# A change to a kernel

A Trainium2 kernel in Tile for eight cores. Each change is traced through the code before it is run; then its result is given, and at the end why.

## The inputs

From the reference program:

~~~python
kernel_name = 'mk_flamingo_gated_d1_seqx_r4_b91f9f'
~~~

The reference program's inputs, by name, type and shape, before any split over the cores:

~~~text
x: bfloat16 [4, 512, 512]
ctx_2048: bfloat16 [4, 512, 512]
mask_Bx1xS2_ff0: bfloat16 [4, 1, 512]
g_xattn: bfloat16 [1]
g_ffn: bfloat16 [1]
L0_ffn_U: bfloat16 [8, 512, 64]
L0_ffn_V: bfloat16 [8, 64, 512]
L0_ffn_W1: bfloat16 [512, 512]
L0_ffn_b1: bfloat16 [512]
L0_ffn_W2: bfloat16 [512, 8]
L0_ffn_b2: bfloat16 [8]
~~~

## The kernel

This version passes the check below.

~~~python
import numpy as np
from concourse import mybir, bass, bass_isa
from concourse.libnrt import (
    PhysicalAddress,
    get_dma_mask_from_physical,
    logical_to_physical_core_id,
)
from concourse.kernels.custom_comms.operand import DstId, remote_transfer
from concourse.masks import make_identity
BF = mybir.dt.bfloat16
F32 = mybir.dt.float32
U16 = mybir.dt.uint16
ALU = mybir.AluOpType
ACT = mybir.ActivationFunctionType
AX = mybir.AxisListType
ET = mybir.EngineType
RED = bass_isa.ReduceOp
GROUPS = [list(range(8))]
P = 128
def input_shard_spec():
    return {
        "x": (("core_a", "core_b"), "hbm", None),
        "ctx_2048": (("core_a", "core_b"), "hbm", None),
        "mask_Bx1xS2_ff0": (("core_a", "core_b"), None, None),
    }
def route(arm, to):
    dst = logical_to_physical_core_id(arm.logical - arm.logical % 8 + to, arm.node_id_4 & 1, trn_type="TRN2")
    pa = PhysicalAddress.from_phys(dst)
    return DstId(rid=pa.rid, pnc=pa.pnc), get_dma_mask_from_physical(arm.pa.phys, dst)
def into_rank0(arm, ranks):
    me = logical_to_physical_core_id(arm.logical - arm.logical % 8, arm.node_id_4 & 1, trn_type="TRN2")
    n = 0
    for r in ranks:
        src = logical_to_physical_core_id(arm.logical - arm.logical % 8 + r, arm.node_id_4 & 1, trn_type="TRN2")
        n += bin(get_dma_mask_from_physical(src, me)).count("1")
    return n
def kernel(tc, ins, outs):
    nc = tc.nc
    x, ctx, mask = ins["x"], ins["ctx_2048"], ins["mask_Bx1xS2_ff0"]
    U, V, W1, W2 = ins["L0_ffn_U"], ins["L0_ffn_V"], ins["L0_ffn_W1"], ins["L0_ffn_W2"]
    b1, b2, g1, g2 = ins["L0_ffn_b1"], ins["L0_ffn_b2"], ins["g_xattn"], ins["g_ffn"]
    out = outs[0]
    with (
        tc.sbuf_pool(name="const", bufs=1) as cp,
        tc.sbuf_pool(name="work", bufs=1) as wp,
        tc.psum_pool(name="pA", bufs=2) as pA,
        tc.psum_pool(name="pB", bufs=2) as pB,
        tc.psum_pool(name="pC", bufs=3) as pC,
        tc.psum_pool(name="pD", bufs=1) as pD,
    ):
        allc = cp.tile([P, 8, 1], F32, name="allc")
        allx = cp.tile([P, 8, 1], F32, name="allx")
        qpeer = cp.tile([P, 2, 512], BF, name="qpeer")
        big = [cp.tile([P, 8, 256], BF, name="big%d" % t) for t in range(4)]
        with (
            tc.collective(
                replica_groups=GROUPS,
                shared_outs=[allc[:], allx[:], qpeer[:]] + [b[:] for b in big],
                sems=12,
            ) as cc,
            tc.manual_schedule(engines={ET.PE, ET.DVE, ET.Activation, ET.Pool, ET.SP}),
        ):
            xs = cp.tile([P, 2, 512], BF, name="xs")
            cs = cp.tile([P, 2, 512], BF, name="cs")
            w1 = cp.tile([P, 4, 512], BF, name="w1")
            w2 = cp.tile([P, 4, 8], BF, name="w2")
            vs = cp.tile([P, 4, 512], BF, name="vs")
            us = cp.tile([P, 4, 8, 64], BF, name="us")
            b1b = cp.tile([P, 512], BF, name="b1b")
            b2b = cp.tile([P, 8], BF, name="b2b")
            gs = cp.tile([P, 2], BF, name="gs")
            mk = cp.tile([P, 512], BF, name="mk")
            nc.sync.dma_start(out=cs[:], in_=ctx[0, :, :].rearrange("(c p) n -> p c n", p=P))
            nc.scalar.dma_start(out=xs[:], in_=x[0, :, :].rearrange("(t p) d -> p t d", p=P))
            nc.sync.dma_start(out=gs[:, 0:1], in_=g1[:].partition_broadcast(P))
            nc.sync.dma_start(out=gs[:, 1:2], in_=g2[:].partition_broadcast(P))
            nc.sync.dma_start(out=mk[:], in_=mask[0, 0, :].partition_broadcast(P))
            nc.sync.dma_start(out=vs[:], in_=V[:, :, :].rearrange("k r d -> (k r) d").rearrange("(c p) d -> p c d", p=P))
            def load_u(c):
                nc.sync.dma_start(out=us[:, c], in_=U[:, c * P:(c + 1) * P, :].rearrange("k p r -> p k r"))
            load_u(0)
            half = nc.tensor.partition_id() % 2
            warm = cp.tile([P, 8], F32, name="warm")
            nc.vector.memset(warm[:], 0.0)
            nc.scalar.activation(warm[:, 0:1], warm[:, 1:2], ACT.Tanh)
            identf = cp.tile([P, P], F32, name="identf")
            make_identity(nc, identf[:])
            ident = cp.tile([P, P], BF, name="ident")
            nc.gpsimd.tensor_copy(ident[:], identf[:])
            mh = cp.tile([P, 4], F32, name="mh")
            nc.vector.memset(mh[:, 0:2], -0.5)
            nc.vector.memset(mh[:, 2:4], 0.5)
            zz = cp.tile([P, 512], BF, name="zz")
            nc.vector.memset(zz[:], 0.0)
            tg = cp.tile([P, 2], F32, name="tg")
            def dummy(n, dep=None):
                d = pB.tile([P, 512], F32, name="B")
                r = zz[:] if dep is None else dep
                for _ in range(n):
                    nc.tensor.matmul(d[:], lhsT=zz[:, 0:P], rhs=r, start=True, stop=True)
            across = pD.tile([P, 2, P], F32, name="dm")
            spare = wp.tile([P, P], F32, name="spare")
            def over_partitions(i, dst, src):
                nc.tensor.transpose(across[:, i, :], src.broadcast_to([P, P]), identf[:])
                return (
                    lambda: nc.vector.tensor_scalar(spare[:], across[:, i, :], 1.0 / 448, 1e-12 / 448, ALU.mult, ALU.max, accum_out=dst),
                    lambda: nc.vector.reciprocal(dst, dst),
                )
            amc = wp.tile([P, 1], F32, name="amc")
            rmc = wp.tile([P, 1], F32, name="rmc")
            st = wp.tile([P, 6], F32, name="st")
            mv = wp.tile([P, 2], F32, name="mv")
            sx1 = wp.tile([P, 1], F32, name="sx1")
            sq1 = wp.tile([P, 1], F32, name="sq1")
            junk = [wp.tile([P, 512], BF, name="junk%d" % t) for t in range(2)]
            ve0 = wp.tile([P, 2], F32, name="ve0")
            rstd = wp.tile([P, 2], F32, name="rstd")
            nm0 = wp.tile([P, 2], F32, name="nm0")
            nb = wp.tile([P, 2], F32, name="nb")
            xn = [wp.tile([P, 512], F32, name="xn%d" % t) for t in range(2)]
            xT = [pA.tile([P, 4, P], F32, name="A") for t in range(2)]
            ax16 = [wp.tile([P, 512], BF, name="ax16%d" % t) for t in range(2)]
            ac16 = wp.tile([P, 2, 512], BF, name="ac16")
            amt = [wp.tile([P, 1], F32, name="amt%d" % t) for t in range(2)]
            rmx = wp.tile([P, 1], F32, name="rmx")
            sc = [wp.tile([P, 1], F32, name="sc%d" % t) for t in range(2)]
            mt = wp.tile([P, 512], F32, name="mt")
            xb = wp.tile([P, 2, 512], F32, name="xb")
            def scale(allt, s, sem, inc):
                cc.wait_inc(sem, inc, acquire=[allt[:]])
                nc.vector.tensor_reduce(s, allt[:].rearrange("p r f -> p (r f)"), AX.X, ALU.min)
            vT = cp.tile([P, 4, 512], BF, name="vT")
            uf = cp.tile([P, 4, 512], BF, name="uf")
            turned = {}
            def v_turn(c):
                if c % 2 == 0:
                    turned["v", c // 2] = pC.tile([P, 8, P], BF, name="C")
                pt = turned["v", c // 2]
                for j in range(4):
                    nc.tensor.transpose(pt[:, c % 2 * 4 + j, :], vs[:, j, c * P:(c + 1) * P], ident[:])
            def v_copy(i):
                nc.scalar.copy(vT[:, 2 * i:2 * i + 2, :], turned["v", i][:].rearrange("p (c j) q -> p c (j q)", c=2))
            def u_turn(j, pool, name):
                if j % 2 == 0:
                    turned["u", j // 2] = pool.tile([P, 4, 2, P], BF, name=name)
                pt = turned["u", j // 2]
                for c in range(4):
                    nc.tensor.transpose(pt[:, c, j % 2, :], us[:, j, :, :].rearrange("p k r -> p (k r)")[:, c * P:(c + 1) * P], ident[:])
            def u_copy(i):
                nc.scalar.copy(uf[:, :, i * 256:i * 256 + 256], turned["u", i][:].rearrange("p c j q -> p c (j q)"))
            ends = wp.tile([P, 2, 2], F32, name="ends")
            scrap = [wp.tile([P, 512], BF, name="scrap%d" % i) for i in range(4)]
            def extreme(t, i):
                lim, op = ((-3.0e38, ALU.max), (3.0e38, ALU.min))[i]
                nc.vector.tensor_scalar(scrap[2 * t + i][:], xs[:, t, :], 1.0, lim, ALU.mult, op, accum_out=ends[:, i, t:t + 1])
            nc.vector.tensor_reduce(amc[:], cs[:], AX.XY, ALU.max, apply_absolute_value=True)
            largest, inverse = over_partitions(0, rmc[:], amc[:])
            dummy(5)
            for c in range(2):
                nc.scalar.activation(ac16[:, c, :], cs[:, c, :], ACT.Abs, scale=16.0)
            nc.scalar.activation(junk[0][:], xs[:, 1, :], ACT.Identity, accum_out=sx1[:])
            nc.gpsimd.tensor_scalar(nm0[:, 1:2], sx1[:], -1.0 / 512, None, ALU.mult)
            nc.scalar.activation(tg[:], gs[:], ACT.Tanh)
            nc.scalar.activation(junk[1][:], xs[:, 1, :], ACT.Square, bias=nm0[:, 1:2], accum_out=sq1[:])
            nc.scalar.activation(mt[:], mk[:], ACT.Identity, scale=tg[:, 0:1])
            nc.vector.bn_stats(st[:], xs[:, 0, :])
            extreme(0, 0)
            nc.vector.bn_aggr(mv[:], st[:])
            nc.gpsimd.tensor_scalar(nm0[:, 0:1], mv[:, 0:1], -1.0, None, ALU.mult)
            nc.gpsimd.tensor_scalar(ve0[:, 0:1], mv[:, 1:2], 1e-5, None, ALU.add)
            largest()
            nc.vector.memset(us[:, 1, 0, 0:1], 0.0)
            nc.vector.tensor_copy(spare[:, 0:1], ac16[:, 1, 0:1])
            inverse()
            inc_c = cc.remote_dma_broadcast_einops(allc[:], rmc[:], remote_sem=cc.sems[0], repeat="R p f -> S p R f")
            for c in range(1, 4):
                load_u(c)
            nc.sync.dma_start(out=w2[:], in_=W2[:, :].rearrange("(c p) k -> p c k", p=P))
            nc.sync.dma_start(out=b1b[:], in_=b1[:].partition_broadcast(P))
            nc.sync.dma_start(out=b2b[:], in_=b2[:].partition_broadcast(P))
            nc.gpsimd.tensor_scalar(ve0[:, 1:2], sq1[:], 1.0 / 512, 1e-5, ALU.mult, ALU.add)
            nc.gpsimd.tensor_tensor(rstd[:], ve0[:], mh[:, 0:2], ALU.pow)
            nc.gpsimd.tensor_tensor(nb[:], nm0[:], rstd[:], ALU.mult)
            extreme(0, 1)
            extreme(1, 0)
            extreme(1, 1)
            v_turn(0)
            v_turn(1)
            nc.gpsimd.tensor_tensor(ends[:], ends[:], rstd[:].unsqueeze(1).broadcast_to([P, 2, 2]), ALU.mult)
            nc.gpsimd.tensor_tensor(ends[:], ends[:], nb[:].unsqueeze(1).broadcast_to([P, 2, 2]), ALU.add)
            CUT, MID, SUB = 576, 320, 768
            qown = wp.tile([P, 2, 512], BF, name="qown")
            qof = qown[:].rearrange("p a b -> p (a b)")
            qt = wp.tile([P, 1024], BF, name="qtc")
            qr = wp.tile([P, 1024], BF, name="qrc")
            cz = wp.tile([P, 1024 - CUT], F32, name="cz")
            qtb = qt[:].bitcast(U16)
            csf = cs[:].rearrange("p a b -> p (a b)")
            scale(allc, sc[1][:], cc.sems[0], inc_c)
            nc.scalar.activation(cz[:], csf[:, CUT:], ACT.Identity, scale=sc[1][:])
            for t in range(2):
                nc.scalar.activation(xn[t][:], xs[:, t, :], ACT.Identity, bias=nb[:, t:t + 1], scale=rstd[:, t:t + 1])
            def ctx_b(lo, hi):
                nc.vector.tensor_scalar(qtb[:, lo:hi], qtb[:, lo:hi], 0x7F80, 0x0040, ALU.bitwise_and, ALU.bitwise_or)
            def ctx_s(lo, hi):
                nc.vector.scalar_tensor_tensor(qr[:, lo:hi], csf[:, lo:hi], sc[1][:], qt[:, lo:hi], ALU.mult, ALU.add)
            def ctx_d(lo, hi):
                nc.vector.tensor_tensor(qof[:, lo:hi], qt[:, lo:hi], qr[:, lo:hi], ALU.subtract)
            nc.vector.tensor_scalar(qt[:], ac16[:].rearrange("p a b -> p (a b)"), sc[1][:], 0.25, ALU.mult, ALU.max)
            ctx_b(CUT, 1024)
            nc.vector.tensor_reduce(amt[0][:], ends[:], AX.XY, ALU.max, apply_absolute_value=True)
            largest, inverse = over_partitions(1, rmx[:], amt[0][:])
            nc.gpsimd.tensor_tensor(qr[:, CUT:], cz[:], qt[:, CUT:], ALU.add)
            ctx_b(0, CUT)
            ctx_s(0, MID)
            largest()
            ctx_d(0, MID)
            inverse()
            inc_x = cc.remote_dma_broadcast_einops(allx[:], rmx[:], remote_sem=cc.sems[1], repeat="R p f -> S p R f")
            nc.gpsimd.tensor_tensor(qof[:, SUB:], qt[:, SUB:], qr[:, SUB:], ALU.subtract)
            ctx_s(MID, CUT)
            ctx_d(CUT, SUB)
            ctx_d(MID, CUT)
            for t in range(2):
                for c in range(4):
                    nc.tensor.transpose(xT[t][:, c, :], xn[t][:, c * P:(c + 1) * P], identf[:])
                nc.scalar.activation(ax16[t][:], xT[t][:].rearrange("p a b -> p (a b)"), ACT.Abs, scale=16.0)
            for c in (2, 3):
                v_turn(c)
            for c in (2, 3):
                u_turn(c, pB, "B")
            for c in (0, 1):
                u_turn(c, pC, "C")
            v_copy(0)
            u_copy(1)
            v_copy(1)
            u_copy(0)
            for arm in tc.SwitchCoreId([ET.Pool], n=256):
                rank = arm.logical % 8
                to, m = route(arm, rank ^ 1)
                cc.remote_dma_fused([
                    remote_transfer(dst_ids=[to], dma_engine_mask=m, remote_sem=cc.sems[2].sem, src=qown[:], dst=qpeer[:])
                ])
            inc_q = 16
            ns = wp.tile([P, 1], F32, name="ns")
            scale(allx, sc[0][:], cc.sems[1], inc_x)
            q_t = [wp.tile([P, 512], BF, name="qtx%d" % t) for t in range(2)]
            q_r = [wp.tile([P, 512], BF, name="qrx%d" % t) for t in range(2)]
            def qa(t):
                nc.vector.tensor_scalar(q_t[t][:], ax16[t][:], sc[0][:], 0.25, ALU.mult, ALU.max)
            def qb(t):
                b = q_t[t][:].bitcast(U16)
                nc.vector.tensor_scalar(b, b, 0x7F80, 0x0040, ALU.bitwise_and, ALU.bitwise_or)
            def qs(t):
                src = xT[t][:].rearrange("p a b -> p (a b)")
                nc.vector.scalar_tensor_tensor(q_r[t][:], src, ns[:], q_t[t][:], ALU.mult, ALU.subtract)
            dq = wp.tile([P, 1], F32, name="dq")
            nc.gpsimd.tensor_scalar(ns[:], sc[0][:], -1.0, None, ALU.mult)
            nc.gpsimd.tensor_tensor(dq[:], sc[0][:], sc[1][:], ALU.mult)
            qa(0)
            qb(0)
            nc.vector.memset(w1[:, :, 0:1], 0.0)
            for c in range(4):
                nc.sync.dma_start(out=w1[:, c, :], in_=W1[c * P:(c + 1) * P, :])
            nc.vector.reciprocal(dq[:], dq[:])
            nc.gpsimd.tensor_tensor(dq[:], dq[:], tg[:, 0:1], ALU.mult)
            for t in range(2):
                nc.gpsimd.tensor_tensor(xb[:, t, :], mt[:], xs[:, t, :], ALU.add)
            qs(0)
            qa(1)
            qb(1)
            qs(1)
            T2 = range(2)
            def both(shape, dt, name):
                return [wp.tile(shape, dt, name=name, bufs=2) for _ in T2]
            pa = [pB.tile([P, 512], F32, name="B") for _ in T2]
            x1 = both([P, 512], F32, "x1")
            sx = both([P, 1], F32, "sx")
            nm = both([P, 1], F32, "nm")
            xc = both([P, 512], BF, "xc")
            mv2 = both([P, 1], F32, "mv2")
            ve = both([P, 1], F32, "ve")
            sd = both([P, 1], F32, "sd")
            rs = both([P, 1], F32, "rs")
            dg = both([P, P], BF, "dg")
            xcT = both([P, 4, P], BF, "xcT")
            hT = both([P, 4, P], BF, "hT")
            mx = both([P, 1], F32, "mx")
            ex = both([P, 8], F32, "ex")
            z = both([P, 8, 64], BF, "z")
            nl = both([P, 8], F32, "nl")
            sm = both([P, 1], F32, "sm")
            fs = both([P, 1], F32, "fs")
            tr = both([P, 1], F32, "tr")
            zT = both([P, 4, P], BF, "zT")
            ot = wp.tile([P, 2, 512], BF, name="ot")
            nrs = both([P, 1], F32, "nrs")
            def attend(t, ks):
                for k in ks:
                    if t == 0 and k == 2:
                        cc.wait_inc(cc.sems[2], inc_q, acquire=[qpeer[:]])
                    q, c = (q_t, q_r)[k // 4][t], k % 4
                    own = c < 2
                    off = (half if own else 1 - half) * 256 + c % 2 * P
                    rhs = qown[:, c, :] if own else qpeer[:, c - 2, :]
                    nc.tensor.matmul(pa[t][:], lhsT=q[:, bass.ds(off, P)], rhs=rhs, start=k == 0, stop=k == 7)
            def residual(t):
                nc.vector.scalar_tensor_tensor(x1[t][:], pa[t][:], dq[:], xb[:, t, :], ALU.mult, ALU.add, accum_out=sx[t][:])
                nc.gpsimd.tensor_scalar(nm[t][:], sx[t][:], -1.0 / 512, 0.0, ALU.mult, ALU.add)
            def centre(t, h):
                cols = slice(h * 256, h * 256 + 256)
                nc.vector.scalar_tensor_tensor(xc[t][:, cols], sx[t][:].broadcast_to([P, 256]), -1.0 / 512, x1[t][:, cols], ALU.mult, ALU.add)
            def spread_of(t):
                nc.scalar.activation(junk[t][:], x1[t][:], ACT.Square, bias=nm[t][:], accum_out=mv2[t][:])
                nc.gpsimd.tensor_scalar(ve[t][:], mv2[t][:], 1.0 / 512, 1e-5, ALU.mult, ALU.add)
                nc.gpsimd.tensor_tensor(sd[t][:], ve[t][:], mh[:, 2:3], ALU.pow)
                if t == 1:
                    nc.gpsimd.tensor_scalar(dg[t][:], ident[:], sd[t][:], 0.0, ALU.mult, ALU.add)
                else:
                    inverse_spread(0)
            def inverse_spread(t):
                nc.gpsimd.tensor_tensor(rs[t][:], ve[t][:], mh[:, 0:1], ALU.pow)
                nc.gpsimd.tensor_scalar(nrs[t][:], rs[t][:], -1.0, None, ALU.mult)
                nc.gpsimd.tensor_tensor(tr[t][:], rs[t][:], tg[:, 1:2], ALU.mult)
            def diagonal(t):
                nc.scalar.activation(dg[t][:], ident[:], ACT.Identity, scale=sd[t][:])
            ph = [[None, None], [None, None]]
            px = [[None, None], [None, None]]
            pv = [None, None]
            pl = [None, None]
            pe = [None, None]
            def transposed(t, h):
                px[t][h] = (pA if h else pC).tile([P, 4, P], BF, name="A" if h else "C")
                for c in (0, 1):
                    nc.tensor.transpose(px[t][h][:, c, :], xc[t][:, (2 * h + c) * P:(2 * h + c + 1) * P], ident[:])
            def evacuate(t, h, copy):
                copy(xcT[t][:, 2 * h:2 * h + 2, :], px[t][h][:, 0:2, :])
            def hidden(t, cs_):
                if ph[t][0] is None:
                    ph[t] = [pC.tile([P, 4, P], F32, name="C") for _ in range(2)]
                for c in cs_:
                    for e in range(4):
                        nc.tensor.matmul(ph[t][e // 2][:, e % 2, :], lhsT=w1[:, c, e * P:(e + 1) * P], rhs=xcT[t][:, c, :], start=e % 2 == 0 and c == 0, stop=False)
            def relu(t):
                for e in range(4):
                    nc.tensor.matmul(ph[t][e // 2][:, e % 2, :], lhsT=b1b[:, e * P:(e + 1) * P], rhs=dg[t][:], start=False, stop=e % 2 == 1)
                nc.scalar.activation(hT[t][:, 0:2, :], ph[t][0][:, 0:2, :], ACT.Relu)
                nc.vector.tensor_scalar(hT[t][:, 2:4, :], ph[t][1][:, 0:2, :], 0.0, None, ALU.max)
            def down(t, cs_):
                if pv[t] is None:
                    pv[t] = pA.tile([P, 8, 64], F32, name="A")
                for c in cs_:
                    nc.tensor.matmul(pv[t][:].rearrange("p k r -> p (k r)"), lhsT=xcT[t][:, c, :], rhs=vT[:, c, :], start=c == 0, stop=c == 3)
            def down_halves(t):
                pv[t] = [(pA if h == 0 else pC).tile([P, 8, 64], F32, name="A" if h == 0 else "C") for h in range(2)]
                for h in range(2):
                    for c in range(4):
                        nc.tensor.matmul(pv[t][h][:, 0:4, :].rearrange("p k r -> p (k r)"), lhsT=xcT[t][:, c, :], rhs=vT[:, c, h * 256:h * 256 + 256], start=c == 0, stop=c == 3)
            def gates(t):
                pl[t] = pD.tile([P, 512], F32, name="dm")
                for e in range(4):
                    nc.tensor.matmul(pl[t][:, 0:8], lhsT=hT[t][:, e, :], rhs=w2[:, e, :], start=e == 0, stop=False)
                nc.tensor.matmul(pl[t][:, 0:8], lhsT=dg[t][:], rhs=b2b[:], start=False, stop=True)
                nc.vector.tensor_scalar(nl[t][:], pl[t][:, 0:8], nrs[t][:], 3.0e38, ALU.mult, ALU.min, accum_out=mx[t][:])
                nc.scalar.activation(ex[t][:], nl[t][:], ACT.Exp, bias=mx[t][:], scale=-1.0, accum_out=sm[t][:])
            def weigh(t):
                for h in range(2):
                    ks = slice(4 * h, 4 * h + 4)
                    v = pv[t][:, ks, :] if t == 0 else pv[t][h][:, 0:4, :]
                    nc.vector.tensor_tensor(z[t][:, ks, :], v, ex[t][:, ks].unsqueeze(2).broadcast_to([P, 4, 64]), ALU.mult)
            def final_scale(t):
                nc.vector.reciprocal(fs[t][:], sm[t][:])
                (nc.gpsimd if t == 0 else nc.vector).tensor_tensor(fs[t][:], fs[t][:], tr[t][:], ALU.mult)
            def turn(t, h, copy):
                zp = (pA if h else pC).tile([P, 4, P], BF, name="A" if h else "C")
                for c in (0, 1):
                    k = 4 * h + 2 * c
                    nc.tensor.transpose(zp[:, c, :], z[t][:, k:k + 2, :].rearrange("p k r -> p (k r)"), ident[:])
                copy(zT[t][:, 2 * h:2 * h + 2, :], zp[:, 0:2, :])
            ov = out[:, :, :].rearrange("b (h t p) d -> t p (b h) d", h=2, t=2)
            po = [[None, None], [None, None]]
            def up(t, h, cs_):
                if po[t][h] is None:
                    po[t][h] = pB.tile([P, 512], F32, name="B")
                for c in cs_:
                    nc.tensor.matmul(po[t][h][:, 0:256], lhsT=zT[t][:, c, :], rhs=uf[:, c, h * 256:h * 256 + 256], start=c == 0, stop=c == 3)
            def result(t, h):
                cols = slice(h * 256, h * 256 + 256)
                nc.vector.scalar_tensor_tensor(ot[:, t, cols], po[t][h][:, 0:256], fs[t][:], x1[t][:, cols], ALU.mult, ALU.add)
            def ship(t):
                halves = [(2 * t + h, slice(h * 256, h * 256 + 256)) for h in range(2)]
                for arm in tc.SwitchCoreId([ET.Pool, ET.SP] + [ET.Activation] * t, n=256):
                    rank = arm.logical % 8
                    to, m = route(arm, 0)
                    if rank != 0:
                        sent = cc.sems[11]
                        for n, cols in halves:
                            cc.remote_dma_fused([
                                remote_transfer(dst_ids=[to], dma_engine_mask=m, remote_sem=cc.sems[3 + 2 * n + rank // 4].sem,
                                                src=ot[:, t, cols], dst=big[n][:, rank, :])
                            ], local_sem=sent)
                        if t == 1:
                            cc.wait_inc(sent, 4 * bin(m).count("1"), acquire_for_writing=[ot[:]], block_collective=True)
                    else:
                        def own(cols=slice(0, 512)):
                            nc.sync.dma_start(out=ov[t, :, 0, cols], in_=ot[:, t, cols])
                        def others(q, n, g):
                            lo, hi = ((1, 4), (4, 8))[g]
                            cols = slice(n % 2 * 256, n % 2 * 256 + 256)
                            cc.wait_inc(cc.sems[3 + 2 * n + g], into_rank0(arm, range(lo, hi)), acquire=[big[n][:, lo:hi, :]])
                            q.dma_start(out=ov[n // 2, :, lo:hi, cols], in_=big[n][:, lo:hi, :])
                        if t == 0:
                            own(slice(0, 256))
                            own(slice(256, 512))
                            for n in (0, 1):
                                for g in range(2):
                                    others(nc.sync, n, g)
                        else:
                            own()
                            for n in (2, 3):
                                others(nc.sync, n, 0)
                                others(nc.scalar, n, 1)
            attend(0, range(8))
            residual(0)
            attend(1, range(6))
            spread_of(0)
            centre(0, 0)
            transposed(0, 0)
            attend(1, (6,))
            centre(0, 1)
            transposed(0, 1)
            attend(1, (7,))
            evacuate(0, 0, nc.vector.tensor_copy)
            evacuate(0, 1, nc.vector.tensor_copy)
            residual(1)
            diagonal(0)
            hidden(0, range(4))
            centre(1, 0)
            relu(0)
            centre(1, 1)
            spread_of(1)
            down(0, (0, 1))
            transposed(1, 0)
            evacuate(1, 0, nc.vector.tensor_copy)
            gates(0)
            inverse_spread(1)
            down(0, (2, 3))
            transposed(1, 1)
            evacuate(1, 1, nc.vector.tensor_copy)
            hidden(1, (0, 1, 2))
            weigh(0)
            final_scale(0)
            turn(0, 0, nc.vector.tensor_copy)
            hidden(1, (3,))
            turn(0, 1, nc.vector.tensor_copy)
            relu(1)
            up(0, 0, range(4))
            result(0, 0)
            up(0, 1, range(4))
            gates(1)
            result(0, 1)
            down_halves(1)
            weigh(1)
            turn(1, 0, nc.vector.tensor_copy)
            turn(1, 1, nc.vector.tensor_copy)
            ship(0)
            final_scale(1)
            up(1, 0, (0, 1))
            up(1, 1, (0,))
            up(1, 0, (2, 3))
            result(1, 0)
            up(1, 1, (1, 2, 3))
            result(1, 1)
            ship(1)
~~~

## The check

Each version is built for the chip and then run in the instruction-level simulator with its race detector on. The run must end, and the outputs must be finite and agree with the reference within bounds. A version can fail by a data race, a semaphore race, a deadlock, NaN or inf, wrong values, a read of memory that it has not written, or a refusal by the build. The simulator fills memory that was never written with NaN and refuses most reads of bytes that still belong to an earlier tile. Tile gives a tile its slot at its first write; tiles of one tag take their slots in the order in which the code first writes them, while other ready work may be reordered; a deadlock over slots is found when the kernel is built. The race detector takes semaphore waits and drains, with what follows from them, as order. Queue order serves between TensorE's matmuls and transposes, except in the row-tile case below; on another engine it does not order a compute instruction's write after an earlier compute instruction's read, whatever the distance. It also counts as data races, when nothing orders them, two engines on one PSUM bank and 32-partition quadrant, reads included; two matmuls from different row tiles of one tiling mode into one bank and quadrant; and two Pool instructions in which different Q7 cores both read or both write the same 16 partitions, the cores being counted from each operand's start partition. A wait on an engine's compute instruction covers its earlier compute instructions. Most reads of SBUF or PSUM bytes last written under another tensor's name are refused, padding included.

## Change 1, to the kernel above

~~~diff
--- before.py
+++ after.py
@@ -51,12 +51,13 @@
         allc = cp.tile([P, 8, 1], F32, name="allc")
         allx = cp.tile([P, 8, 1], F32, name="allx")
         qpeer = cp.tile([P, 2, 512], BF, name="qpeer")
-        big = [cp.tile([P, 8, 256], BF, name="big%d" % t) for t in range(4)]
+        PIECES = [(0, 0, 256), (0, 256, 256), (1, 0, 128), (1, 128, 256), (1, 384, 128)]
+        big = [cp.tile([P, 8, w], BF, name="big%d" % i) for i, (_, _, w) in enumerate(PIECES)]
         with (
             tc.collective(
                 replica_groups=GROUPS,
                 shared_outs=[allc[:], allx[:], qpeer[:]] + [b[:] for b in big],
-                sems=12,
+                sems=14,
             ) as cc,
             tc.manual_schedule(engines={ET.PE, ET.DVE, ET.Activation, ET.Pool, ET.SP}),
         ):
@@ -378,48 +379,46 @@
                     nc.tensor.transpose(zp[:, c, :], z[t][:, k:k + 2, :].rearrange("p k r -> p (k r)"), ident[:])
                 copy(zT[t][:, 2 * h:2 * h + 2, :], zp[:, 0:2, :])
             ov = out[:, :, :].rearrange("b (h t p) d -> t p (b h) d", h=2, t=2)
-            po = [[None, None], [None, None]]
-            def up(t, h, cs_):
-                if po[t][h] is None:
-                    po[t][h] = pB.tile([P, 512], F32, name="B")
+            po = [None] * len(PIECES)
+            def up(n, cs_):
+                t, lo, w = PIECES[n]
+                if po[n] is None:
+                    po[n] = (pD if n == 4 else pB).tile([P, 512], F32, name="dm" if n == 4 else "B")
                 for c in cs_:
-                    nc.tensor.matmul(po[t][h][:, 0:256], lhsT=zT[t][:, c, :], rhs=uf[:, c, h * 256:h * 256 + 256], start=c == 0, stop=c == 3)
-            def result(t, h):
-                cols = slice(h * 256, h * 256 + 256)
-                nc.vector.scalar_tensor_tensor(ot[:, t, cols], po[t][h][:, 0:256], fs[t][:], x1[t][:, cols], ALU.mult, ALU.add)
+                    nc.tensor.matmul(po[n][:, 0:w], lhsT=zT[t][:, c, :], rhs=uf[:, c, lo:lo + w], start=c == 0, stop=c == 3)
+            def result(n):
+                t, lo, w = PIECES[n]
+                nc.vector.scalar_tensor_tensor(ot[:, t, lo:lo + w], po[n][:, 0:w], fs[t][:], x1[t][:, lo:lo + w], ALU.mult, ALU.add)
             def ship(t):
-                halves = [(2 * t + h, slice(h * 256, h * 256 + 256)) for h in range(2)]
+                mine = [n for n, piece in enumerate(PIECES) if piece[0] == t]
                 for arm in tc.SwitchCoreId([ET.Pool, ET.SP] + [ET.Activation] * t, n=256):
                     rank = arm.logical % 8
                     to, m = route(arm, 0)
                     if rank != 0:
-                        sent = cc.sems[11]
-                        for n, cols in halves:
+                        for n in mine:
+                            _, lo, w = PIECES[n]
                             cc.remote_dma_fused([
                                 remote_transfer(dst_ids=[to], dma_engine_mask=m, remote_sem=cc.sems[3 + 2 * n + rank // 4].sem,
-                                                src=ot[:, t, cols], dst=big[n][:, rank, :])
-                            ], local_sem=sent)
+                                                src=ot[:, t, lo:lo + w], dst=big[n][:, rank, :])
+                            ], local_sem=cc.sems[13])
                         if t == 1:
-                            cc.wait_inc(sent, 4 * bin(m).count("1"), acquire_for_writing=[ot[:]], block_collective=True)
+                            cc.wait_inc(cc.sems[13], len(PIECES) * bin(m).count("1"), acquire_for_writing=[ot[:]], block_collective=True)
                     else:
                         def own(cols=slice(0, 512)):
                             nc.sync.dma_start(out=ov[t, :, 0, cols], in_=ot[:, t, cols])
                         def others(q, n, g):
                             lo, hi = ((1, 4), (4, 8))[g]
-                            cols = slice(n % 2 * 256, n % 2 * 256 + 256)
+                            cols = slice(PIECES[n][1], PIECES[n][1] + PIECES[n][2])
                             cc.wait_inc(cc.sems[3 + 2 * n + g], into_rank0(arm, range(lo, hi)), acquire=[big[n][:, lo:hi, :]])
-                            q.dma_start(out=ov[n // 2, :, lo:hi, cols], in_=big[n][:, lo:hi, :])
+                            q.dma_start(out=ov[t, :, lo:hi, cols], in_=big[n][:, lo:hi, :])
                         if t == 0:
                             own(slice(0, 256))
                             own(slice(256, 512))
-                            for n in (0, 1):
-                                for g in range(2):
-                                    others(nc.sync, n, g)
                         else:
                             own()
-                            for n in (2, 3):
-                                others(nc.sync, n, 0)
-                                others(nc.scalar, n, 1)
+                        for n in mine:
+                            others(nc.sync, n, 0)
+                            others(nc.scalar if t else nc.sync, n, 1)
             attend(0, range(8))
             residual(0)
             attend(1, range(6))
@@ -454,21 +453,20 @@
             hidden(1, (3,))
             turn(0, 1, nc.vector.tensor_copy)
             relu(1)
-            up(0, 0, range(4))
-            result(0, 0)
-            up(0, 1, range(4))
+            up(0, range(4))
+            result(0)
+            up(1, range(4))
             gates(1)
-            result(0, 1)
+            result(1)
             down_halves(1)
             weigh(1)
             turn(1, 0, nc.vector.tensor_copy)
             turn(1, 1, nc.vector.tensor_copy)
             ship(0)
             final_scale(1)
-            up(1, 0, (0, 1))
-            up(1, 1, (0,))
-            up(1, 0, (2, 3))
-            result(1, 0)
-            up(1, 1, (1, 2, 3))
-            result(1, 1)
+            for n in (2, 3, 4):
+                up(n, (0, 1))
+            for n in (2, 3, 4):
+                up(n, (2, 3))
+                result(n)
             ship(1)
~~~

### Trace

1. The diff, hunk by hunk.
- `PIECES` lists five output pieces as (t, first column, width). `big` grows from four [P, 8, 256] tiles to five of widths 256, 256, 128, 256, 128, all in `shared_outs`.
- `sems` goes from 12 to 14.
- `up` and `result` are indexed by piece. `po` is a list of five; pieces 0 to 3 use tag "B", and piece 4 uses pD's tag "dm".
- `ship` loops over `mine`; the remote semaphore is `3 + 2 * n + rank // 4`, the local one is `cc.sems[13]`, and the wait is `len(PIECES) * bin(m).count("1")`.
- `others` takes its columns from `PIECES` and its row from `t`; the loops over pieces are merged.
- In the tail, the second token half runs three pieces: c 0,1 for all three, then c 2,3 with a result after each.

2. SBUF for `big`. Before: 4 × 8 × 256 × 2 = 16384 bytes per partition. After: 8 × (256+256+128+256+128) × 2 = 8 × 1024 × 2 = 16384. There is no growth. The names are `big0` to `big4`, each distinct.

3. Do the pieces cover every column once? For t = 0: 0–256 and 256–512. For t = 1: 0–128, 128–384 (128 + 256) and 384–512. There is no gap and no overlap. `uf[:, c, lo:lo + w]` ends at 512, the edge of `uf`; `x1` and `ot` have the same bound.

4. Semaphore indices. For n = 0 the pair is 3, 4; for n = 2 it is 7, 8; for n = 4 it is 11, 12. Index 13 is the local one, and 0, 1, 2 serve the earlier exchanges. The largest is 13 and `sems=14` supplies it. Does old index 11 collide with piece 4's remote use? The old `sent = cc.sems[11]` is removed, so sem 11 now has only piece 4's increments from ranks 1–3.

5. Increments against waits on rank 0. For piece n, ranks 1, 2, 3 have rank // 4 = 0 and ranks 4–7 have 1. `others` waits on `into_rank0(arm, range(lo, hi))` with ranges (1, 4) and (4, 8), which sums the mask popcounts of exactly those senders. Each sender sends each piece once. No partial set can reach the full sum, and each (piece, group) has its own semaphore. The Trainium skill's DMA page warns that two in-flight DMAs sharing a semaphore can pass an intermediate count; here every wait asks for the whole total, so that hazard is not met.

6. The local count. On ranks 1–7, `ship(0)` issues 2 transfers with `local_sem=cc.sems[13]` and `ship(1)` issues 3, so 5 in all. The wait asks for 5 × popcount(m). The old code had 2 + 2 transfers and asked for 4 × popcount, the same per-transfer rule. Could a wait of 5 fire early? Only if one transfer added more than popcount, and then the old factor of 4 would not have been the total either. It covers all reads of `ot`. Rank 0 neither sends nor waits on sem 13.

7. Remote shapes. For piece 2, src is `ot[:, 1, 0:128]`, [128, 128], and dst is `big[2][:, rank, :]`, [128, 128]. Piece 3: [128, 256] on both sides. Piece 4: src `ot[:, 1, 384:512]`, dst of width 128. Rows are 256 bytes for the narrow pieces; the DMA page treats runs under 512 B as slow, not illegal. Element alignment holds at byte offsets 0, 256 and 768 in the row.

8. Output DMAs. `others` shadows `lo, hi` locally as ranks, and takes `cols` from `PIECES[n][1]` and `[2]`. For n = 3, g = 1: `ov[1, :, 4:8, 128:384]` is [128, 4, 256] and `big[3][:, 4:8, :]` is [128, 4, 256]. For n = 4, g = 0: [128, 3, 128] on both sides. `ov[t]` replaces `ov[n // 2]`; for n = 4 the old expression would have given 2, but it is gone. The DRAM regions are disjoint between pieces and ranks, and row 0 is written by `own` alone. `big` rows 1–7 are all written by senders before the acquiring read; row 0 is never read.

9. Engines in the switch. For t = 0 `nc.scalar if t else nc.sync` is sync, and the list is Pool and SP. For t = 1 scalar is used and `[ET.Activation] * t` includes it. Queue order for t = 0 is n0g0, n0g1, n1g0, n1g1, as before.

10. Slots of tag "B" (2 buffers). The last users are po[0], po[1], po[2], po[3]. po[2] takes po[0]'s slot after `result(0)`, and po[3] takes po[1]'s after `result(1)`. Both results stand on the vector queue well before the tail and need only t = 0 data. No cycle forms.

11. Slot of tag "dm" (1 buffer). First writes in code order: `across`, pl[0], pl[1], po[4]. Is pl[1] finished before po[4] is first written? Its only reader is the `nl[1]` tensor_scalar in `gates(1)`, issued before `result(1)`; the Exp reads `nl`, not PSUM. So `up(4, (0, 1))` waits for a DVE instruction that needs nothing from it. The skill's PSUM page puts a bank at 2 KiB, and [P, 512] F32 is exactly one; the pools total 2+2+3+1 = 8 banks, unchanged.

12. Accumulation. Three groups are open at once after the first loop: po[2] and po[3] in the two B banks, po[4] in pD's. A `start` clears bits across its whole bank on every quadrant it writes, here all of them, so sharing would break them; they share none. Each group runs c = 0 with start, 1, 2, then 3 with stop. c 0,1 read `zT[1][:, 0:2]` from `turn(1, 0)`, and c 2,3 read `zT[1][:, 2:4]` from `turn(1, 1)`, both traced earlier.

13. Bank conflicts. `result(2)` reads po[2]'s bank while PE writes po[3]'s, then `result(3)` runs against po[4]. The banks differ, and each result depends on its own stop matmul. The widths read, `po[n][:, 0:w]`, equal those written, so no unwritten PSUM is read.

14. Order on `ot`. `ship(0)` reads `ot[:, 0]`, while results 2 to 4 write `ot[:, 1]`; these are disjoint. `ship(1)` follows all three results, and its `own()` reads the full row they fill. `fs[1]` comes from `final_scale(1)` ahead of `result(2)`.

15. Weighing. No fault was found. The riskiest new access is po[4] in pD's single bank with three groups open; it is closed because pl[1]'s sole reader, `nl[t]` in `gates(1)`, precedes it and waits for nothing later. Next is the local count, closed by 2 + 3 = `len(PIECES)`. The forecast is a pass.

Verdict before the run: it passes the check (chance of passing: 90 in 100).

### Result

The version passed the check.

## Why change 1 passed

A near version deadlocked:

~~~text
concourse.bass_interp.DeadlockException: Deadlock detected!
 Core 5 deadlocked waiting for Sem97 (barrier_Pool_Activation_PE_DVE_SP_release), sem=0 is_ge 1 in instruction I-10116
 Core 5 deadlocked waiting for Sem108 (collective_7_88), sem=0 is_ge 48 in instruction I-12612
~~~

From that version to this one:

~~~diff
--- before.py
+++ after.py
@@ -396,5 +396,4 @@
                     to, m = route(arm, 0)
                     if rank != 0:
-                        sent = cc.sems[13]
                         for n in mine:
                             _, lo, w = PIECES[n]
@@ -402,7 +401,7 @@
                                 remote_transfer(dst_ids=[to], dma_engine_mask=m, remote_sem=cc.sems[3 + 2 * n + rank // 4].sem,
                                                 src=ot[:, t, lo:lo + w], dst=big[n][:, rank, :])
-                            ], local_sem=sent)
+                            ], local_sem=cc.sems[13])
                         if t == 1:
-                            cc.wait_inc(sent, 2 * len(PIECES) * bin(m).count("1"), acquire_for_writing=[ot[:]], block_collective=True)
+                            cc.wait_inc(cc.sems[13], len(PIECES) * bin(m).count("1"), acquire_for_writing=[ot[:]], block_collective=True)
                     else:
                         def own(cols=slice(0, 512)):
~~~

The easiest place to break was the local completion count. On ranks 1–7, `for n in mine` sends 2 pieces in `ship(0)` and 3 in `ship(1)`, each with `local_sem=cc.sems[13]`. The wait asks for `len(PIECES) * bin(m).count("1")`, 5 times the mask's popcount: one popcount per send. The removed code paired 2 + 2 sends with a factor of 4.

The near version asked for `2 * len(PIECES)`, 10 popcounts, from the same 5 sends. With `block_collective=True` this is a real Pool wait, so Pool would stop there for ever. The rule comes from the code's count and the settled behaviour of `wait_inc`.

The message does not print that wait. It names core 5 at an unreleased barrier and at a collective semaphore with 0 of 48. Likely 48 is 3 senders times a popcount of 16, the group (1, 4) total which rank 0's arm announces and the join would pad on core 5; the semaphore stands at 0, so with Pool stuck that padding had not come. Between the versions only two things differ: the name `sent` for the same `cc.sems[13]`, which changes nothing, and this factor.

The other new sharing is closed too: the remote indices run from 0 to 12, so 13 is met by no remote increment, and `po[4]` takes the "dm" bank after `pl[1]`'s only reader, in `gates(1)`.

On a chip. No chip run of this version is shown, and a pass in the simulator leaves that open.

The trace in hindsight. Step 6 decided it: 2 + 3 sends against `len(PIECES)`. It took the per-send increment from the passing factor of 4 rather than from a printed rule; the near version's deadlock at twice the factor, and this pass, agree with it. Two steps go too far. Step 12 says of `turn(1, 0)` and `turn(1, 1)` "both traced earlier", but no earlier step traces them. The code does support the columns: `turn` fills `zT` 0:2 for h = 0 and 2:4 for h = 1. Step 6 says that rank 0 neither sends nor waits on sem 13; that holds for its arm alone, since the join pads a count announced in another arm and the end of the kernel waits for every announced count. The pass settles, for the simulator, the doubts over the "dm" slot in step 11 and the remote totals in step 5.

To carry over. When a change alters the number of remote sends that share one local semaphore, recount the sends over every call that precedes the blocking wait and compare the sum with the factor in that wait.
